# A change to a kernel

A Trainium2 kernel in raw Bass. Each change is traced through the code before it is run; then its result is given, and at the end why.

## The inputs

From the reference program:

~~~python
kernel_name = 'mk_flamingo_gated_d4_seqx_r8_15da02'
~~~

The reference program's inputs, by name, type and shape:

~~~text
x: float32 [4, 256, 256]
ctx_512: float32 [4, 256, 64]
g_xattn: float32 [4]
g_ffn: float32 [4]
L0_xattn_W_k: float32 [64, 64]
L0_xattn_b_k: float32 [64]
L0_xattn_ln_gamma: float32 [256]
L0_xattn_ln_beta: float32 [256]
L0_ffn_router_w: float32 [256, 64]
L0_ffn_router_bias: float32 [64]
L0_ffn_wg: float32 [64, 256, 64]
L0_ffn_wu: float32 [64, 256, 64]
L0_ffn_wd: float32 [64, 64, 256]
L0_ffn_swg: float32 [2, 256, 256]
L0_ffn_swu: float32 [2, 256, 256]
L0_ffn_swd: float32 [2, 256, 256]
L1_ffn_ln1_w: float32 [256]
L1_ffn_ln2_w: float32 [256]
L1_ffn_Wq: float32 [256, 256]
L1_ffn_Wk: float32 [256, 256]
L1_ffn_Wv: float32 [256, 256]
L1_ffn_Wo: float32 [256, 256]
L1_ffn_A: float32 [256, 16]
L1_ffn_B: float32 [16, 1024]
L1_ffn_W_in_base: float32 [1024, 256]
L1_ffn_W_up_base: float32 [1024, 256]
L1_ffn_W_down: float32 [256, 1024]
L2_xattn_W: float32 [1, 128]
L2_xattn_b: float32 [1]
L2_ffn_w1: float32 [1024, 256]
L2_ffn_b1: float32 [1024]
L2_ffn_ln_g: float32 [1024]
L2_ffn_ln_b: float32 [1024]
L2_ffn_w2: float32 [256, 1024]
L2_ffn_b2: float32 [256]
L3_xattn_Wc: float32 [256, 256]
L3_xattn_bc: float32 [256]
L3_ffn_gamma: float32 [256]
L3_ffn_beta: float32 [256]
L3_ffn_mu: float32 [256, 16, 128]
L3_ffn_scale: float32 [1]
L3_ffn_W1: float32 [16, 256, 64]
L3_ffn_b1: float32 [16, 64]
L3_ffn_W2: float32 [16, 64, 256]
L3_ffn_b2: float32 [16, 256]
~~~

## The kernel

This version passes the check below. Parts that the changes do not touch are left out, as marked.

~~~python
from collections import namedtuple
from contextlib import ExitStack
import numpy as np
import concourse.bass as bass
from concourse import mybir
P = 128
ALU = mybir.AluOpType
ACT = mybir.ActivationFunctionType
F32 = mybir.dt.float32
FR = mybir.dt.float32r
BF16 = mybir.dt.bfloat16
I32 = mybir.dt.int32
AX = mybir.AxisListType.X
B, N, D = 4, 256, 256
NT = N // P
DC = D // P
CD = 64
E, F = 64, 64
TOPK = 4
PAIRS = E // 2 + 4
F1 = 1024
R = 16
SE, SS, SH = 16, 128, 64
SLOTS = SE * SS
MASKED = -1e30
BIG = 3e38
ROUND = 1.5 * 2.0 ** 23
TOKENS = B * N
T0 = 2 * NT
HALVES = TOKENS // 512
ATTENTIONS = {"l1x": (32, 4, 8, False), "l1f": (16, 1, 16, True), "l3x": (16, 4, 16, False)}
K_SLOTS = ((0, 1, 4), ((2, 0), (5, 0), (3, 1)))
Q_SLOTS = ((0, 2, 5), ((1, 0), (4, 0), (3, 2)))
GROUPS = {"A": [("l1x", b, g) for b in range(B) for g in range(4)] + [("l1f", b, g) for b in range(B) for g in range(2)],
          "C": [("l3x", b, g) for b in range(B) for g in range(2)]}
FIRST = {(L, b): min(s for s, (l, c, _) in enumerate(groups) if (l, c) == (L, b))
# ... lines 37 to 42 stand in the diff
    return sum(tiles_of(L) for L, _, _ in GROUPS[stream][:s])
def bank_uses(stream):
    at = []
    for s, (L, b, g) in enumerate(GROUPS[stream]):
        at.append((s - 1, 2, 0, ("m", s)))
        at.append((s - 3, 3, 1, ("q", s, 0)))
        if L != "l1x":
            at.append((s - 3, 6, 1, ("q", s, 1)))
        if L == "l1f" or g == 0:
            at.append((s - 3, 5, 2, ("k", s, 0)))
            if L != "l3x":
                at.append((s - 3, 7, 2, ("k", s, 1)))
# ... lines 55 to 63 stand in the diff
    return {key: n for n, (_, _, _, key) in enumerate(sorted(at))}
USES = {stream: bank_uses(stream) for stream in GROUPS}
def maxima_landed(stream, s):
    return 16 * sum(2 if GROUPS[stream][n][0] == "l1x" else 1 for n in range(s % 2, s + 1, 2))
STAGES = (
    ("p0", "xT_ps", "xT", "kvT_ps", "kv_ps", "kvT", "kv", "xn", "oT_ps", "sim_ps", "l0_ln_done", "l0_exp",
     "router_ps", "router_max", "router_exp", "comb", "comb_ps", "comb_high"),
    ("q_parts", "kx_parts", "kf_parts", "made", "left0", "left1", "q_scores", "maxed", "max_parts", "landed0",
     "landed1", "scores", "probs", "pv", "vx", "vf", "xn_made", "ln_x", "key_ones", "at_done", "l1f_xn", "l1f_in", "atT_ps", "atT",
     "mod_ps", "modT", "mh", "ffn_up", "ffn_silu", "ffn_gu", "ffn_down", "ffn_out", "mu_squares", "mu_products",
     "mu_parts", "mu_partsT_ps", "mu_partsT", "mu_spread", "mu_normed", "l3f_xl", "l3f_rs", "l3f_xT_ps", "l3f_xT",
     "logits_ps", "logits_out", "logits_max", "row_parts", "row_partsT_ps", "row_partsT", "row_max_all", "row_max_read",
     "logitsT_ps", "slots_max", "lT_less_max", "combine", "slot_parts", "slot_partsT_ps", "slot_partsT", "slot_max_all",
     "logits_less_max", "dispatch", "proj_ps", "proj_out", "ones_columns", "soft_up", "soft_pre", "soft_hidden",
     "slot_sums_ps", "slot_sums", "gathered_ps", "gathered", "soft_out",
     "c_turned", "cT2", "sj_ps", "si", "l2_sig", "l2_norm", "l2_xn", "l2_mean", "l2_xc", "l2_r1", "l2_q1", "q1T_ps",
     "q1T", "l2_up", "l2_pre", "l2_silu", "l2_gelu", "l2_stats", "l2_norm2", "l2_z", "l2_zg", "l2_ln", "l2_sq", "l2_r2",
     "l2_q2", "q2T_ps", "q2T", "l2_down", "l2_rows", "l2_bias_row", "l2_bias"),
    ("",) * 24 + ("pick_ready", "weights_high", "weights_split", "downs_split", "gate_made", "up_made", "gate_used",
                  "hidden_full", "hidden_high", "hidden_made", "up_used", "weight_made", "hidden_used", "experts_out", "y_rows",
                  "xs_updated", "abs_sums", "abs_total", "ternary", "prep_made", "prep_done", "wa_made"))
L2_BANKS = ((4, 5, 6), (3, 4, 5))
Q2T_USE, DOWN_USE = (9, 10, 12, 14), (11, 13, 15, 16)
L2_FREED = ([("q1T", 1)] + [("l2_pre", n + 1) for n in range(8)] +
            [("q2T", 1), ("q2T", 2), ("l2_rows", 1), ("q2T", 3), ("l2_rows", 2), ("q2T", 4), ("l2_rows", 3), ("l2_rows", 4)])
L2_TOTAL = {"q1T": 1, "l2_pre": 8, "q2T": 4, "l2_rows": 4}
X_TURNED_AT = (7, 0)
LOGITS_AT = ((7, 2), (7, 4), (7, 6), (7, 7), (8, 0), (8, 2), (8, 5), (8, 6))
LOGITS_OUT_AT = ((7, 3), (7, 5), (7, 7), (8, 0), (8, 1), (8, 3), (8, 6), (8, 7))
LOGITS_MAX_AT = ((7, 5), (7, 7), (8, 0), (8, 1), (8, 2), (8, 5), (8, 6), (8, 7))
class Steps:
    def __init__(self, eng, sem):
        self.eng, self.sem, self.n = eng, sem, 0
    def __call__(self, *instructions):
        for ins in instructions:
            ins.then_inc(self.sem, 1)
        self.n += len(instructions)
        self.eng.wait_ge(self.sem, self.n)
def flamingo(nc, I, out):
    with ExitStack() as ctx:
        sems, batch_sems = {}, []
        def once(name):
            if name in STAGES[2]:
                return S(name)
            if name not in sems:
                sems[name] = ctx.enter_context(nc.semaphore(name))
            return sems[name]
        def S(name):
            for names in STAGES:
                if name in names:
                    name = f"of_stage{names.index(name)}"
            if name not in sems:
                sems[name] = ctx.enter_context(nc.semaphore(name))
                batch_sems.append(sems[name])
            return sems[name]
        top = [(nc.sbuf_base + 63) // 64 * 64]
        high = [0]
        def sb(name, shape, dt=F32):
            size = int(np.prod(shape[1:])) * (2 if dt == BF16 else 4)
            t = nc.alloc_sbuf_tensor_at(name, list(shape), dt, offset=top[0])
            top[0] += (size + 31) // 32 * 32
            high[0] = max(high[0], top[0])
            return t
        bank = [ctx.enter_context(nc.psum_tensor(f"bank{k}", [P, 512], F32)) for k in range(8)]
        bankb = [k[:, :].bitcast(BF16) for k in bank]
        xs = sb("xs", [P, B * NT, D])
        ctxs = sb("ctxs", [P, B * NT, CD])
        ident = sb("ident", [P, P])
        identb = sb("identb", [P, P], BF16)
# ... lines 133 to 344 left out
        def key_operand(L, b, s, h, rows, keys):
            if L == "l1x":
# ... lines 347 to 350 left out
        def value_operand(L, b, ti, h):
            if L == "l1x":
# ... lines 353 to 396 left out
        def _(sp):
# ... lines 398 to 464 left out
            def maxima_to_rows(stream, s):
# ... lines 466 to 468 left out
                if L == "l1x":
# ... lines 470 to 508 left out
        def _(pe):
# ... lines 510 to 764 left out
            def attention(stream):
# ... lines 766 to 777 left out
                def turn_queries(s, m):
# ... lines 779 to 782 left out
                    if L == "l1x":
# ... lines 784 to 796 left out
                def turn_keys(s, m):
# ... lines 798 to 801 left out
                    for j in range(4):
                        for i in range(NT):
                            dst = slice(j * N + i * P, j * N + (i + 1) * P)
                            if L == "l1x":
# ... lines 806 to 812 left out
                def by_query(s, k):
# ... lines 814 to 816 left out
                    if k == 0:
                        has_left(("q", s, 0))
                        if L == "l1f" or g == 0:
                            has_left(("k", s, 0))
                            if L == "l1x":
                                has_left(("k", s, 1))
                    if L != "l1x" and k == (1 if L == "l1f" else 2):
# ... lines 824 to 843 left out
                    else:
                        i, j = k // 4, k % 4
                        for f in range(2):
                            if L == "l1x":
# ... lines 848 to 861 left out
                def by_key(s, k):
# ... lines 863 to 888 left out
                    else:
                        ti, j = k // 4, k % 4
                        if L == "l1x":
# ... lines 892 to 916 left out
                                          stop=False, skip_group_check=True)
                            else:
                                last = mm(to[strip, e * N + P:(e + 1) * N], v, t.prob[4 + h // 4][:, h % 4 * P:(h % 4 + 1) * P],
                                          start=False, stop=True, skip_group_check=True)
                    last.then_inc(S("pv"), 1)
                def rows_again(s):
                    pe.wait_ge(S("oT"), s + 1)
                    to, _ = take(("o", s))
                    for e in range(2):
                        for i in range(NT):
                            last = pe.transpose(to[:, (2 * e + i) * P:(2 * e + i + 1) * P],
                                                t.otr[:, s % 2, e * N + i * P:e * N + (i + 1) * P], ident[:, :])
                    last.then_inc(S("made"), 1)
                def turn_rows(b, which):
                    pe.wait_ge(S("l1f_in"), 2 * b + which + 1)
                    to, _ = take(("t", b, which))
                    four_transposes(pe, to, (tmp, qr)[which], ident[:, :]).then_inc(S("made"), 1)
                def queries_and_keys(b, i, cc):
                    if i == 0 and cc == 0:
                        has_left(("t", b, 0))
                    if cc == 0:
                        take(("qk", b, i))
                    _, to, _ = of_use(stream, ("qk", b, i))
                    last = mm(to[:, :], xT[:, cc, i * P:(i + 1) * P], wqkvT[:, cc, 0:512], start=cc == 0, stop=cc == 1)
                    if cc == 1:
                        last.then_inc(S("made"), 1)
                def values(b, i):
                    if i == 0:
                        take(("v", b))
                    _, to, _ = of_use(stream, ("v", b))
                    for cc in range(DC):
                        last = mm(to[:, i * D:(i + 1) * D], xT[:, cc, i * P:(i + 1) * P], wqkvT[:, cc, 512:768],
                                  start=cc == 0, stop=cc == 1)
                    if i == 1:
                        last.then_inc(S("made"), 1)
                def turn_attended(b):
                    pe.wait_ge(S("at_done"), 2 * b + 2)
                    to, _ = take(("at", b))
                    four_transposes(pe, to, at_c[:, b % 2, :, :], ident[:, :]).then_inc(S("made"), 1)
                def project(b):
                    has_left(("at", b))
                    to, _ = take(("proj", b))
                    for i in range(NT):
                        for cc in range(DC):
                            last = mm(to[:, i * D:(i + 1) * D], atTc[:, cc, i * P:(i + 1) * P], wcT[:, cc, :],
                                      start=cc == 0, stop=cc == 1)
                    last.then_inc(S("made"), 1)
                there = USES[stream]
                S_ = len(groups)
                inside = lambda s: 0 <= s < S_
                for sl in range(-3, S_ + (1 if stream == "A" else 2)):
                    for k in range(8):
                        if inside(sl) and k < tiles_of(groups[sl][0]):
                            by_key(sl, k)
                        if k == 1 and inside(sl - 1):
                            weighted(sl - 1, 1)
                        if k == 5 and inside(sl):
                            weighted(sl, 0)
                        if k == 2 and inside(sl + 1):
                            turn_maxima(sl + 1)
                        if k == 3 and inside(sl + 3):
                            turn_queries(sl + 3, 0)
                        if k == 6 and ("q", sl + 3, 1) in there:
                            turn_queries(sl + 3, 1)
                        if k == 5 and ("k", sl + 3, 0) in there:
                            turn_keys(sl + 3, 0)
                        if k == 7 and ("k", sl + 3, 1) in there:
                            turn_keys(sl + 3, 1)
                        if k == 4 and inside(sl - 1):
# ... lines 986 to 1006 stand in the diff
                                    turn_attended(b)
                                if (sl, k) == (e + 2, 3):
                                    project(b)
                        if inside(sl + 2) and k < tiles_of(groups[sl + 2][0]):
                            by_query(sl + 2, k)
                        if stream == "C":
                            if (sl, k) == (-3, 7):
                                turn_inputs(1)
                                for i in range(T0):
                                    l2_up(1, i)
                            if (sl, k) == (-1, 7):
                                l2_last(1)
                            if (sl, k) == X_TURNED_AT:
                                turn_x(0)
                            if (sl, k) in LOGITS_AT:
                                logits(0, LOGITS_AT.index((sl, k)))
                            if (sl, k) == (9, 1):
                                turn_row_maxima(0)
                            if (sl, k) == (9, 2):
                                spread_row_maxima(0)
                assert used[0] == len(there) - 1
                for r in (used[0] - 1, used[0]):
                    pe.wait_ge(S(f"left{r % 2}"), r // 2 + 1)
            attention("A")
            pe.wait_ge(S("at_done"), 2 * B)
            end_of_batch(pe)
            pe.wait_ge(once("batch_cleared"), B // 2 + 1)
            for h in range(HALVES):
                for cc in range(DC):
                    for i in range(T0):
                        last = pe.transpose(bank[2 * h + cc][:, i * P:(i + 1) * P],
                                            at_f[:, 2 * h + i // NT, i % NT, cc * P:(cc + 1) * P], ident[:, :])
                    last.then_inc(S("atT_ps"), 1)
            for h in range(HALVES):
                for cc in range(DC):
                    mm(bank[4 + h][0:R, :], am[:, cc, :], hT[:, cc, h * 512:(h + 1) * 512], start=cc == 0, stop=cc == 1)
            for h in range(HALVES):
                pe.wait_ge(S("atT"), 2 * h + 2)
                for cc in range(DC):
                    last = mm(bank[6 + h][0:R, :], wa[:, cc, :], atT[:, cc, h * 512:(h + 1) * 512], start=cc == 0, stop=cc == 1)
                last.then_inc(S("mod_ps"), 1)
            for h in range(HALVES):
                pe.wait_ge(S("modT"), h + 1)
                for i in range(T0):
                    last = pe.transpose(bank[6 + h][0:CD, i * P:(i + 1) * P], ctxs[:, T0 * h + i, :], ident[:, :])
                last.then_inc(S("c_turned"), 1)
            for h in range(HALVES):
                pe.wait_ge(S("cT2"), h + 1)
                pe.wait_ge(S("mh"), h + 1)
                mm(bank[4 + h][:, :], l2wj[:, :], cT8[:, h * 512:(h + 1) * 512], start=True, stop=True).then_inc(S("sj_ps"), 1)
            def gate_and_up(h, f):
                n, fs, tok = 8 * h + f, slice(f * P, (f + 1) * P), slice(h * 512, (h + 1) * 512)
                if n >= 2:
                    pe.wait_ge(S("ffn_gu"), n - 1)
                g, u = bank[2 * (n % 2)], bank[2 * (n % 2) + 1]
                for cc in range(DC):
                    mm(g[:, :], winT[:, cc, fs], hT[:, cc, tok], start=cc == 0, stop=False)
                for cc in range(DC):
                    mm(u[:, :], wupT[:, cc, fs], hT[:, cc, tok], start=cc == 0, stop=cc == 1)
                pe.wait_ge(S("mh"), h + 1)
                mm(g[:, :], bm[:, fs], mh[:, tok], start=False, stop=True).then_inc(S("ffn_up"), 1)
            def down(h, i):
                n = T0 * h + i
                if n == 0:
                    pe.wait_ge(S("l2_sig"), 2 * T0)
                elif n == T0:
                    pe.wait_ge(S("ffn_gu"), 2 * F1 // P)
                if n % T0 >= 2:
                    pe.wait_ge(S("ffn_out"), n - 1)
# ... lines 1076 to 1216 left out
        def _(act):
# ... lines 1218 to 1302 left out
            def sums_out(b):
                act.wait_ge(S("slot_sums_ps"), b + 1)
                copy(sT[:, :], bank[6][:, 0:N]).then_inc(S("slot_sums"), 1)
            def hidden_soft(b, ch):
                h = hs[:, 4 * ch:4 * ch + 4, :]
                act.wait_ge(S("soft_pre"), 4 * b + ch + 1)
                act.activation(h, h, ACT.Gelu).then_inc(S("soft_hidden"), 1)
            def gathered(b, g):
                act.wait_ge(S("gathered_ps"), 4 * b + g + 1)
                copy(aT[:, 2 * g:2 * g + 2, :], bank[g % 2][:, :].rearrange("p (q t) -> p q t", q=2)).then_inc(S("gathered"), 1)
            def attention(stream):
                groups, t = GROUPS[stream], ROOM[stream]
                def leaves(key, out_, view, rows=slice(0, P)):
                    r, full, half = of_use(stream, key)
                    act.wait_ge(S("made"), r + 1)
                    copy(out_, view(full, half)).then_inc(S(f"left{r % 2}"), 1)
                def norm(b):
                    if b >= 2:
                        act.wait_ge(S("q_parts"), LAST[groups[0][0], b - 2] + 1)
                    for i in range(NT):
                        n = NT * b + i
                        last = act.activation(t.xn[:, b % 2, i, :], xs[:, n, :], ACT.Identity, bias=nmx[:, n:n + 1],
                                              scale=rsx[:, n:n + 1])
                    last.then_inc(S("xn_made"), 1)
                def queries(s, m):
                    if groups[s][0] == "l1x":
                        leaves(("q", s, 0), t.qT[:, s % 4, 0:4, :], lambda full, half: half[:, :])
                    else:
                        leaves(("q", s, m), t.qT[0:96, s % 4, 4 * m:4 * m + 4, :], lambda full, half: half[0:96, :])
                def maxima(s):
                    if s >= 2:
                        act.wait_ge(S(f"landed{s % 2}"), maxima_landed(stream, s - 2))
                    leaves(("m", s), t.mT[:, s % 2, :], lambda full, half: half[0:24, 0:N])
                def exps(s, k):
                    L, b, g = groups[s]
                    n = tiles_before(stream, s) + k
                    act.wait_ge(S("scores"), n + 1)
                    if s > 0:
                        act.wait_ge(S("pv"), 2 * (s - 1) + k // 4 + 1)
                    act.activation(t.prob[k][:, :], bank[3 + n % 2][:, :], ACT.Exp).then_inc(S("probs"), 1)
                def results(s):
                    act.wait_ge(S("pv"), 2 * s + 2)
                    if s >= 2:
                        act.wait_ge(S("made"), of_use(stream, ("o", s - 2))[0] + 1)
                    copy(t.otr[:, s % 2, :], bank[5][:, :]).then_inc(S("oT"), 1)
                S_ = len(groups)
                inside = lambda s: 0 <= s < S_
                act.wait_ge(S("ln_x"), 1)
                norm(0)
                if stream == "C":
                    norm(1)
                    l2_first_quantised(1)
                for sl in range(-3, S_ + 2):
                    for k in range(8):
                        if inside(sl) and k < tiles_of(groups[sl][0]):
                            exps(sl, k)
                        if stream == "A" and k == 0 and inside(sl + 5) and groups[sl + 5][0] == "l1x" and groups[sl + 5][2] == 0:
                            norm(groups[sl + 5][1])
                        if stream == "C" and k == 0 and inside(sl + 4) and groups[sl + 4][1] >= 2 and groups[sl + 4][2] == 0:
                            if groups[sl + 4][1] == 2:
                                act.wait_ge(S("ln_x"), 2)
                            norm(groups[sl + 4][1])
                        if k == 2 and inside(sl - 1):
                            results(sl - 1)
                        if k == 3 and inside(sl + 1):
                            maxima(sl + 1)
                        if k == 4 and inside(sl + 3):
                            queries(sl + 3, 0)
                        if k == 7 and inside(sl + 3) and groups[sl + 3][0] == "l1f":
# ... lines 1372 to 1386 stand in the diff
                            elif (sl, k) == (LAST["l3x", b] + 2, 0):
                                if b > 0:
                                    act.wait_ge(S("made"), of_use(stream, ("proj", b - 1))[0] + 1)
                                leaves(("at", b), atTc[:, :, :], lambda full, half: full[:, :])
                        if stream == "C":
                            if (sl, k) == (-3, 7):
                                l2_inputs_turned(1)
                                for i in range(T0):
                                    l2_silu(1, i)
                            if (sl, k) == (-2, 6):
                                for i in range(T0):
                                    l2_gelu(1, i)
                            if (sl, k) == (-1, 7):
                                for i in range(T0):
                                    l2_square(1, i)
                                for i in range(T0):
                                    l2_second_quantised(1, i)
                                for i in range(T0):
                                    l2_hidden_turned(1, i)
                            if (sl, k) == (X_TURNED_AT[0], X_TURNED_AT[1] + 1):
                                x_turned(0)
                            if (sl, k) in LOGITS_OUT_AT:
                                logits_out(0, LOGITS_OUT_AT.index((sl, k)))
                            if (sl, k) == (9, 1):
                                row_maxima_turned(0)
            act.wait_ge(once("prepared"), 1)
            attention("A")
            end_of_batch(act)
            act.wait_ge(once("batch_cleared"), B // 2 + 1)
            for h in range(HALVES):
                for cc in range(DC):
                    act.wait_ge(S("atT_ps"), 2 * h + cc + 1)
                    copy(atT[:, cc, h * 512:(h + 1) * 512], bank[2 * h + cc][:, :]).then_inc(S("atT"), 1)
            for h in range(HALVES):
                act.wait_ge(S("mod_ps"), h + 1)
                act.activation(modT[:, h * 512:(h + 1) * 512], bank[6 + h][0:R, :], ACT.Tanh).then_inc(S("modT"), 1)
            for h in range(HALVES):
                act.wait_ge(S("c_turned"), h + 1)
                copy(cT8[:, h * 512:(h + 1) * 512], bank[6 + h][0:CD, :]).then_inc(S("cT2"), 1)
            act.wait_ge(S("si"), 1)
            for h in range(HALVES):
                act.wait_ge(S("sj_ps"), h + 1)
                for i in range(T0):
                    act.activation(sig[h][:, i, :], bank[4 + h][:, i // NT * N:(i // NT + 1) * N], ACT.Sigmoid,
                                   bias=l2v[:, T0 * h + i:T0 * h + i + 1]).then_inc(S("l2_sig"), 1)
            def gate_silu(h, f):
                n = 8 * h + f
                act.wait_ge(S("ffn_up"), n + 1)
                if n >= 2:
                    act.wait_ge(S("ffn_gu"), n - 1)
                act.activation(sgf[n % 2][:, :], bank[2 * (n % 2)][:, :], ACT.Silu).then_inc(S("ffn_silu"), 1)
            def l2_normed(h):
                act.wait_ge(S("l2_norm"), h + 1)
                for i in range(T0):
                    act.activation(xn2[h][:, i, :], l2_rows_of(h, i), ACT.Identity, bias=l2v[:, 12 + i:13 + i],
                                   scale=l2v[:, 8 + i:9 + i]).then_inc(S("l2_xn"), 1)
            def l2_centred(h):
                act.wait_ge(S("l2_mean"), h + 1)
                for i in range(T0):
                    act.activation(xn2[h][:, i, :], l2_rows_of(h, i), ACT.Identity, bias=l2v[:, 16 + i:17 + i])\
                        .then_inc(S("l2_xc"), 1)
            def l2_first_quantised(h):
                for i in range(T0):
                    act.wait_ge(S("l2_r1"), T0 * h + i + 1)
                    act.activation(q1[:, i, :], xn2[h][:, i, :], ACT.Identity, bias=l2v[:, 56:57]).then_inc(S("l2_q1"), 1)
            def l2_inputs_turned(h):
                act.wait_ge(S("q1T_ps"), h + 1)
                copy(q1T[:, :, :], of_l2(h, 0)[1][:, :].rearrange("p (c t) -> p c t", c=DC)).then_inc(S("q1T"), 1)
            def l2_silu(h, i):
# ... lines 1456 to 1531 left out
        def _(dve):
# ... lines 1533 to 1744 left out
            def attention(step, stream):
# ... lines 1746 to 1750 left out
                def operands(s, key):
# ... lines 1752 to 1756 left out
                    elif L == "l1x":
                        out_, rows = kTx[:, b % 2, place, :], slice(0, P)
                        last = LAST[L, b - 2] if b >= 2 else -1
# ... lines 1760 to 1768 left out
                def max_of(s, k):
# ... lines 1770 to 1776 left out
                    else:
                        i, j = (1, k - 2) if L == "l1f" else (k // 4, k % 4)
                        if L == "l1x":
# ... lines 1780 to 1783 left out
                def results(s):
                    L, b, g = groups[s]
                    HD = ATTENTIONS[L][2]
                    at = at_x if L == "l1x" else at_f[:, b, :, :] if L == "l1f" else at_c[:, b % 2, :, :]
                    r, full, _ = of_use(stream, ("o", s))
                    dve.wait_ge(S("made"), r + 1)
                    step(V.reciprocal(t.rc[:, :], full[:, :].rearrange("p (k d) -> p k d", d=32)[:, :, HD]))
                    if L == "l1x":
                        o = full[:, :].rearrange("p (f i v e d) -> p f i v e d", f=2, i=NT, v=2, e=2)
                        w = t.rc[:, :].rearrange("p (f i v e) -> p f i v e", f=2, i=NT, v=2)
                        step(*[tt(at[:, i, 64 * g:64 * g + 64].rearrange("p (v f e d) -> p f v e d", v=2, f=2, e=2)[:, f],
                                  o[:, f, i, :, :, 0:HD], w[:, f, i, :, :].unsqueeze(3).broadcast_to([P, 2, 2, HD]), ALU.mult)
                               for i in range(NT) for f in range(2)])
                    else:
                        o = full[:, :].rearrange("p (e i j d) -> p e i j d", e=2, i=NT, j=4)
                        w = t.rc[:, :].rearrange("p (e i j) -> p e i j", e=2, i=NT)
                        step(*[tt(at[:, i, 128 * g:128 * g + 128].rearrange("p (j e d) -> p e j d", e=2, d=HD),
                                  o[:, :, i, :, 0:HD], w[:, :, i, :].unsqueeze(3).broadcast_to([P, 2, 4, HD]), ALU.mult)
                               for i in range(NT)])
                    dve.sem_inc(S(f"left{r % 2}"), 1)
                    if L != "l1x":
                        dve.sem_inc(S("at_done"), 1)
                def between(b, n):
                    rows = xs[:, NT * b:NT * b + NT, :]
                    if n == 0:
                        step(*[stt(out=rows[:, i, :], in0=at_x[:, i, :], scalar=gates[:, 1:2], in1=rows[:, i, :],
                                   op0=ALU.mult, op1=ALU.add) for i in range(NT)])
                        step(*[V.bn_stats(bn[:, i, :], rows[:, i, :]) for i in range(NT)])
                    elif n == 1:
                        step(*[V.bn_aggr(mv[:, i, :], bn[:, i, :]) for i in range(NT)])
                        step(*[ts(ve[:, NT * k:NT * k + NT], mv[:, 0:NT, 1], m, a, ALU.mult, ALU.add)
                               for k, (m, a) in enumerate(((1.0, 1e-5), (1.0 + 1e-6, 1e-6 * 1e-5)))])
                        rsqrt_seed(step, rs[:, 0:4], ve[:, 0:4])
                    elif n < 5:
                        rsqrt_turn(step, rs[:, 0:4], ve[:, 0:4])
                    elif n == 5:
                        if b > 0:
                            dve.wait_ge(S("l1f_in"), 2 * b)
                        step(*[ts(xnf[:, i, :], rows[:, i, :], mv[:, i, 0:1], rs[:, NT + i:NT + i + 1], ALU.subtract, ALU.mult)
                               for i in range(NT)])
                        dve.sem_inc(S("l1f_xn"), 1)
                    elif n == 6:
                        step(*[ts(xno[:, i, :], rows[:, i, :], mv[:, i, 0:1], rs[:, i:i + 1], ALU.subtract, ALU.mult)
                               for i in range(NT)])
                    else:
                        step(*[stt(out=rows[:, i, :], in0=xno[:, i, :], scalar=gates[:, 5:6], in1=rows[:, i, :],
                                   op0=ALU.mult, op1=ALU.add) for i in range(NT)])
                def add_projected(b):
                    rows = xs[:, NT * b:NT * b + NT, :]
                    r, full, _ = of_use(stream, ("proj", b))
                    step(*[stt(out=rows[:, i, :], in0=rowsD["L3_xattn_bc"][:, :], scalar=gates[:, 3:4], in1=rows[:, i, :],
                               op0=ALU.mult, op1=ALU.add) for i in range(NT)])
                    dve.wait_ge(S("made"), r + 1)
                    step(*[stt(out=rows[:, i, :], in0=full[:, i * D:(i + 1) * D], scalar=gates[:, 3:4], in1=rows[:, i, :],
                               op0=ALU.mult, op1=ALU.add) for i in range(NT)])
                    dve.sem_inc(S(f"left{r % 2}"), 1)
                S_, there = len(groups), USES[stream]
                inside = lambda s: 0 <= s < S_
                for sl in range(-3, S_ + 2):
                    for k in range(8):
                        if inside(sl + 2) and k < tiles_of(groups[sl + 2][0]):
                            max_of(sl + 2, k)
                        if k == 4 and inside(sl - 1):
                            results(sl - 1)
                        if k == 5 and ("k", sl + 3, 0) in there:
                            operands(sl + 3, ("k", sl + 3, 0))
                        if k == 7 and ("k", sl + 3, 1) in there:
                            operands(sl + 3, ("k", sl + 3, 1))
                        if k == 7 and inside(sl + 3) and groups[sl + 3][0] == "l3x":
                            operands(sl + 3, ("q", sl + 3, 1))
                        for b in range(B):
                            if stream == "A":
                                e = LAST["l1x", b]
                                if sl == e + 1 and k >= 6:
# ... lines 1858 to 1868 stand in the diff
                                                  full[:, :].rearrange("p (i h d) -> p i h d", i=NT, d=16))\
                                        .then_inc(S(f"left{r % 2}"), 1)
                                    dve.wait_ge(S(f"left{r % 2}"), r // 2 + 1)
                                    dve.sem_inc(S("vf"), 1)
                            elif (sl, k) == (LAST["l3x", b] + 2, 4):
                                add_projected(b)
                        if stream == "C":
                            if (sl, k) == (-3, 7):
                                for i in range(T0):
                                    l2_pre(1, i)
                            if (sl, k) == (-1, 7):
                                for i in range(T0):
                                    l2_stats(1, i)
                                l2_norm2(1)
                                l2_shift(1)
                                l2_round_hidden(1)
                                l2_add(1)
                                stats_of(step, 0.25, range(T0, 2 * T0))
                                dve.sem_inc(S("ln_x"), 1)
                            if (sl, k) == (6, 5):
                                norm_tokens(step, 0)
                            if (sl, k) in LOGITS_MAX_AT:
                                logits_max(0, LOGITS_MAX_AT.index((sl, k)))
                            if (sl, k) == (8, 7):
                                row_max_parts(step, 0)
                            if (sl, k) == (9, 3):
                                row_max_read(step, 0)
            step = Steps(dve, S("dve_step"))
            attention(step, "A")
            end_of_batch(dve)
            dve.wait_ge(once("batch_cleared"), B // 2 + 1)
            step = Steps(dve, S("dve_step"))
            step(*[V.tensor_tensor_reduce(out=sgf[0][:, i * CD:(i + 1) * CD], in0=ctxs[:, i, :], in1=l2wi[:, :], scale=1.0,
                                          scalar=0.0, op0=ALU.mult, op1=ALU.add, accum_out=l2v[:, i:i + 1])
                   for i in range(2 * T0)])
            step(ts(l2v[:, 0:8], l2v[:, 0:8], l2b[:, 0:1], None, ALU.add), V.memset(l2v[:, 56:57], -ROUND),
                 ts(rowsD["L2_ffn_b2"][:, :], rowsD["L2_ffn_b2"][:, :], gates[:, 6:7], None, ALU.mult))
            dve.sem_inc(S("si"), 1)
            dve.sem_inc(S("l2_bias_row"), 1)
            for h in range(HALVES):
                dve.wait_ge(S("modT"), h + 1)
                tok = slice(h * 512, (h + 1) * 512)
                stt(out=mh[:, tok], in0=modT[:, tok], scalar=0.1, in1=bank[4 + h][0:R, :], op0=ALU.mult, op1=ALU.mult)\
                    .then_inc(S("mh"), 1)
            def hidden(h, f):
                n = 8 * h + f
                dve.wait_ge(S("ffn_silu"), n + 1)
                tt(gu[:, h, f, :], bank[2 * (n % 2) + 1][:, :], sgf[n % 2][:, :], ALU.mult).then_inc(S("ffn_gu"), 1)
            def add_down(h, i):
                dve.wait_ge(S("ffn_down"), T0 * h + i + 1)
                row = xs[:, T0 * h + i, :]
                stt(out=row, in0=bank[(4, 0)[h] + i % 2][:, 0:D], scalar=gates[:, 5:6], in1=row,
                    op0=ALU.mult, op1=ALU.add).then_inc(S("ffn_out"), 1)
            def slot_norms():
                dve.wait_ge(S("mu_products"), 1)
                step(V.tensor_copy(cmx[:, :], bank[6][:, 0:SE]))
                rsqrt(step, rbc[:, 0:SE], cmx[:, :])
                step(tt(cmx[:, :], cmx[:, :], rbc[:, 0:SE], ALU.mult))
                step(ts(cmx[:, :], cmx[:, :], 1e-12, None, ALU.max))
                step(V.reciprocal(rbc[:, 0:SE], cmx[:, :]))
                three_parts(step, [mst[:, 0, k, 0:SE] for k in range(3)], rbc[:, 0:SE], cmr[:, 0:SE])
                dve.sem_inc(S("mu_parts"), 1)
            def scale_slots(ch):
                dve.wait_ge(S("mu_spread"), ch + 1)
                m = mun[:, :, ch * 512:(ch + 1) * 512]
                tt(m, m, bank[6 + ch % 2][:, :].unsqueeze(1).broadcast_to([P, DC, 512]), ALU.mult).then_inc(S("mu_normed"), 1)
            tiles = range(T0)
            def l2_scores(h):
                dve.wait_ge(S("l2_sig"), T0 * (h + 1))
# ... lines 1938 to 2094 left out
        def _(pool):
# ... lines 2096 to 2168 left out
            def attention(step, stream):
# ... lines 2170 to 2184 left out
                def keys(s):
                    L, b, g = groups[s]
                    if b > 0:
                        pool.wait_ge(S("made"), of_use(stream, ("k", FIRST[L, b - 1], 1 if L == "l1x" else 0))[0] + 1)
                    c = ctxs[:, NT * b:NT * b + NT, :]
                    if L == "l1x":
# ... lines 2191 to 2196 left out
                def values(s):
                    L, b, g = groups[s]
                    if b >= 2:
                        pool.wait_ge(S("pv"), 2 * LAST[L, b - 2] + 2)
                    c = ctxs[:, NT * b:NT * b + NT, :]
                    if L == "l1x":
                        step(G.tensor_copy(vstx[:, b % 2, :, 0:72].rearrange("p i (h d) -> p i h d", d=9)[:, :, :, 0:8],
                                           c.rearrange("p i (h d) -> p i h d", d=8)))
                    else:
                        step(G.tensor_copy(vstc[:, b % 2, :, 0:68].rearrange("p i (h d) -> p i h d", d=17)[:, :, :, 0:16],
                                           c.rearrange("p i (h d) -> p i h d", d=16)))
                    pool.sem_inc(S("vx"), 1)
                def queries(s):
                    L, b, g = groups[s]
                    if s >= 2:
                        pool.wait_ge(S("made"), of_use(stream, ("q", s - 2, 0 if groups[s - 2][0] == "l1x" else 1))[0] + 1)
                    if L != "l1f" and g == 0:
                        pool.wait_ge(S("xn_made"), b + 1)
                    if L == "l1x":
                        six_parts(t.qst[:, s % 2, :].rearrange("p (i h s d) -> p s i h d", i=NT, h=8, s=8),
                                  t.xn[:, b % 2, :, 64 * g:64 * g + 64].rearrange("p i (h d) -> p i h d", d=8), Q_SLOTS)
                    else:
                        src = t.xn[:, b % 2] if L == "l3x" else qkf[:, b % 2, :, 0:D]
                        if L == "l1f" and g == 0:
                            for i in range(NT):
                                r, _, _ = of_use(stream, ("qk", b, i))
# ... lines 2223 to 2233 left out
                def max_parts(s):
# ... lines 2235 to 2237 left out
                    halves = 2 if groups[s][0] == "l1x" else 1
# ... lines 2239 to 2257 left out
                for sl in range(-4, S_ + 1):
# ... lines 2259 to 2265 left out
                    if inside(sl + 1) and groups[sl + 1][0] != "l1f" and groups[sl + 1][2] == 0:
                        values(sl + 1)
# ... lines 2268 to 2277 left out
                    if stream == "A":
                        for b in range(B):
                            if sl == LAST["l1x", b] + 2:
# ... lines 2281 to 2324 left out
~~~

## The check

Each version is built for the chip and then run in the instruction-level simulator with its race detector on. The run must end, and the outputs must be finite and agree with the reference within bounds. A version can fail by a data race, a semaphore race, a deadlock, NaN or inf, wrong values, a read of memory that it has not written, or a refusal by the build. The simulator fills memory that was never written with NaN and refuses most reads of bytes that still belong to an earlier tile.

## Change 1, to the kernel above

~~~diff
--- before.py
+++ after.py
@@ -37,6 +37,21 @@
          for groups in GROUPS.values() for L, b, _ in groups}
 LAST = {(L, b): max(s for s, (l, c, _) in enumerate(groups) if (l, c) == (L, b))
         for groups in GROUPS.values() for L, b, _ in groups}
+Between = namedtuple("Between", "t0 t0_out t1 t1_out qk0 qk0_out qk1 qk1_out v v_out")
+def between_at(b):
+    e = LAST["l1x", b]
+    if b == B - 1:
+        return Between(t0=(e + 2, 6), t0_out=(e + 2, 7), t1=(e + 2, 7), t1_out=(e + 3, 0), qk0=((e + 3, 0), (e + 3, 1)),
+                       qk0_out=(e + 3, 1), qk1=((e + 3, 5), (e + 3, 5)), qk1_out=(e + 3, 5), v=((e + 4, 0), (e + 4, 1)),
+                       v_out=(e + 4, 1))
+    if b == B - 2:
+        return Between(t0=(e + 3, 0), t0_out=(e + 3, 1), t1=(e + 3, 1), t1_out=(e + 3, 2), qk0=((e + 4, 0), (e + 4, 1)),
+                       qk0_out=(e + 4, 1), qk1=((e + 5, 0), (e + 5, 1)), qk1_out=(e + 5, 2), v=((e + 6, 0), (e + 6, 1)),
+                       v_out=(e + 6, 1))
+    return Between(t0=(e + 3, 0), t0_out=(e + 3, 1), t1=(e + 3, 1), t1_out=(e + 3, 2), qk0=((e + 3, 5), (e + 3, 6)),
+                   qk0_out=(e + 3, 7), qk1=((e + 4, 0), (e + 4, 1)), qk1_out=(e + 4, 2), v=((e + 4, 5), (e + 4, 6)),
+                   v_out=(e + 4, 7))
+BETWEEN = [between_at(b) for b in range(B)]
 def tiles_of(L):
     return 6 if ATTENTIONS[L][3] else 8
 def tiles_before(stream, s):
@@ -55,9 +70,9 @@
         at.append((s + 1, 4, 3, ("o", s)))
     for b in range(B):
         if stream == "A":
-            e = LAST["l1x", b]
-            at += [(e + 2, 6, 4, ("t", b, 0)), (e + 2, 7, 4, ("t", b, 1)), (e + 3, 0, 4, ("qk", b, 0)),
-                   (e + 3, 5, 4, ("qk", b, 1)), (e + 4, 0, 4, ("v", b))]
+            w = BETWEEN[b]
+            at += [(*w.t0, 4, ("t", b, 0)), (*w.t1, 4, ("t", b, 1)), (*w.qk0[0], 4, ("qk", b, 0)),
+                   (*w.qk1[0], 4, ("qk", b, 1)), (*w.v[0], 4, ("v", b))]
         else:
             e = LAST["l3x", b]
             at += [(e + 1, 7, 4, ("at", b)), (e + 2, 3, 4, ("proj", b))]
@@ -986,21 +1001,20 @@
                             rows_again(sl - 1)
                         for b in range(B):
                             if stream == "A":
-                                e = LAST["l1x", b]
-                                if (sl, k) == (e + 2, 6):
+                                w = BETWEEN[b]
+                                if (sl, k) == w.t0:
                                     turn_rows(b, 0)
-                                if (sl, k) == (e + 2, 7):
+                                if (sl, k) == w.t1:
                                     turn_rows(b, 1)
-                                if sl == e + 3 and k < 2:
-                                    queries_and_keys(b, 0, k)
-                                if (sl, k) == (e + 3, 5):
-                                    queries_and_keys(b, 1, 0)
-                                    if b >= 2:
-                                        queries_and_keys(b, 1, 1)
-                                if (sl, k) == (e + 3, 6) and b < 2:
-                                    queries_and_keys(b, 1, 1)
-                                if sl == e + 4 and k < 2:
-                                    values(b, k)
+                                for cc in range(DC):
+                                    if (sl, k) == w.qk0[cc]:
+                                        queries_and_keys(b, 0, cc)
+                                for cc in range(DC):
+                                    if (sl, k) == w.qk1[cc]:
+                                        queries_and_keys(b, 1, cc)
+                                for i in range(NT):
+                                    if (sl, k) == w.v[i]:
+                                        values(b, i)
                             else:
                                 e = LAST["l3x", b]
                                 if (sl, k) == (e + 1, 7):
@@ -1372,15 +1386,15 @@
                             queries(sl + 3, 1)
                         for b in range(B):
                             if stream == "A":
-                                e = LAST["l1x", b]
-                                if (sl, k) == (e + 2, 7):
+                                w = BETWEEN[b]
+                                if (sl, k) == w.t0_out:
                                     if b > 0:
                                         act.wait_ge(S("made"), of_use(stream, ("v", b - 1))[0] + 1)
                                     leaves(("t", b, 0), xT[:, :, :], lambda full, half: full[:, :])
-                                if (sl, k) == (e + 3, 0):
+                                if (sl, k) == w.t1_out:
                                     leaves(("t", b, 1), hT[:, :, b * N:(b + 1) * N],
                                            lambda full, half: full[:, :].rearrange("p (c t) -> p c t", c=DC))
-                                if (sl, k) == (e + 3, 1):
+                                if (sl, k) == w.qk0_out:
                                     if b >= 2:
                                         act.wait_ge(S("kf_parts"), 2 * (b - 2) + 2)
                                     leaves(("qk", b, 0), qkf[:, b % 2, 0, :], lambda full, half: full[:, :])
@@ -1858,11 +1872,11 @@
                                     between(b, k - 6)
                                 if sl == e + 2 and k < 6:
                                     between(b, k + 2)
-                                if (sl, k) == (e + 3, 6 if b < 2 else 5):
+                                if (sl, k) == BETWEEN[b].qk1_out:
                                     if b >= 2:
                                         dve.wait_ge(S("kf_parts"), 2 * (b - 2) + 2)
                                     leaves(("qk", b, 1), qkf[:, b % 2, 1, :], lambda full, half: full[:, :])
-                                if (sl, k) == (e + 4, 1):
+                                if (sl, k) == BETWEEN[b].v_out:
                                     r, full, _ = of_use(stream, ("v", b))
                                     dve.wait_ge(S("made"), r + 1)
                                     V.tensor_copy(vstf[:, b, :, 0:272].rearrange("p i (h d) -> p i h d", d=17)[:, :, :, 0:16],
~~~

### Trace

1. Hunks in order.
 - Hunk 1 adds `Between`, `between_at`, `BETWEEN`: slot positions for the work between l1x and l1f of batch b.
 - Hunk 2 makes `bank_uses` take the keys ("t",b,0/1), ("qk",b,0/1), ("v",b) from that table; the use numbers r, and so bank, `made` and `left0`/`left1` values, change.
 - Hunk 3 (PE) places `turn_rows`, `queries_and_keys`, `values` from the table.
 - Hunk 4 (ACT) moves the copies to `xT`, `hT` and `qkf[..,0,..]`.
 - Hunk 5 (DVE) moves the copies to `qkf[..,1,..]` and `vstf`.
 No buffer, shape or semaphore is new.

2. Numbers. Stream A has l1x at s=0..15 and l1f at s=16..23. `LAST["l1x",b]` = 3, 7, 11, 15.
 - b=0: t0 (6,0), t1 (6,1), qk0 (6,5)/(6,6), qk1 (7,0)/(7,1), v (7,5)/(7,6). Before, these began at (5,6), (5,7), (6,0), (6,5), (7,0).
 - b=1: the same plus 4 slots.
 - b=2: t0 (14,0), t1 (14,1), qk0 (15,0)/(15,1), qk1 (16,0)/(16,1), v (17,0)/(17,1).
 - b=3: t0 (17,6), t1 (17,7), qk0 (18,0)/(18,1), qk1 (18,5) twice, v (19,0)/(19,1). These equal the old positions.

3. Does the PE issue order still equal the sorted order of `bank_uses`? In each k the PE does maxima, queries, keys, `rows_again`, then the `for b` loop, matching orders 0 to 4. Two order-4 entries at one (sl,k) would sort by key: none coincide (batch 2's v is (17,0), batch 3's t0 is (17,6)). The number of entries is unchanged, so `assert used[0] == len(there) - 1` still counts right.

4. Can another use be taken between a `take` and its `made` increment? `queries_and_keys` takes at cc=0 and increments at cc=1; `values` likewise with i. The pairs (k=0,k=1) have no other entry at k=1. The pairs (k=5,k=6) occur at sl=6, 7, 10, 11. There sl+3 = 9, 10, 13, 14 are l1x groups with g≠0, so `("q", s, 1)` at k=6 does not exist and neither do the k keys. Nothing intervenes. For b=3 both cc fall in (18,5). `made` stays in use order.

5. Is every bank released in time, with alternating banks? The parity counters imply that use r needs use r-2 left; the body of `take` is left out, but `left{r % 2}` with `r // 2 + 1` shows the form. Trip sl=6:
 - Uses are k0(8) at (5,5), k1(8) at (5,7), t0 (6,0), t1 (6,1), m(7) (6,2), q(9) (6,3), o(5) (6,4), qk0 (6,5).
 - t0 needs k0(8), left by DVE at (5,5). t1 needs k1(8), left by DVE at (5,7), after `max_of(7,7)`, whose scores PE issued in (5,7).
 - m(7) needs t0, left by ACT at (6,1) after `exps(6,1)`, whose scores PE issued at the start of (6,1).
 - q(9) needs t1, left by ACT at (6,2) after `results(5)`. That waits `pv` 12, which `weighted(5,1)` gives at PE (6,1).
 - o(5) needs m(7) from ACT (6,3); qk0 needs q(9) from ACT (6,4).
 Every wait points to an earlier PE position.

6. Trip sl=7: qk1 (7,0) needs o(5), left by DVE (6,4). m(8) (7,2) needs qk0 from ACT (6,7). q(10) (7,3) needs qk1 from DVE (7,2), after `max_of(9,2)`, fed by PE (7,2). v (7,5) needs q(10) from ACT (7,4). In sl=8, q(11) at k=3 needs v from DVE (7,7). b=1 repeats this. No cycle.

7. Trip sl=14, where l1f keys crowd in.
 - t0 needs q(16,1), left by ACT (13,7). t1 needs k(16,1), left by DVE (13,7). m(15) needs t0 from ACT (14,1); q(17,0) needs t1 from ACT (14,2).
 - qk0 (15,0) needs q(17,1) from ACT (14,7). q(18,0) (15,3) needs qk0 from ACT (15,1).
 - qk1 (16,0) and v (17,0) follow q(18,1) and q(19,1) in the same way. q(19,0) (16,3) needs qk1 from DVE (16,2); q(20,0) (17,3) needs v from DVE (17,1).
 Closed.

8. Is batch 2 now too late for its readers? Pool `queries(20)` waits for qk(2,0) and qk(2,1), and PE turns them at (17,3); the data land by DVE (16,2). Pool could block on it before producing maxima parts that DVE (16,2) depends on through PE. The Pool loop's order is partly left out. The printed table still settles the comparison: batch 3 starts at s=22, its qk1 leaves at (18,5), which is (s-4,5). Batch 2 starts at s=20 and leaves at (s-4,2), earlier in the same pattern of l1f slots. qk0 is at (s-5,1) against (s-4,1). So batch 2 asks no more of Pool than the unchanged batch 3. v at (s-3,1) equals batch 3's.

9. Is `xT` overwritten early? ACT waits `of_use(stream, ("v", b - 1))[0] + 1` on `made` before t0. For b=3 at (17,7), v of batch 2 is done at PE (17,1), before t0 at (17,6). For b=2, v of batch 1 ends at (11,6). The wait orders the data and cannot block. PE reads `xT` only after `has_left(("t", b, 0))`; ACT's t0 copies precede qk0 in all four batches.

10. `qkf[:, b % 2]`: batch 2 overwrites batch 0's half after `kf_parts` reaches 2, as before. ACT moves from (14,1) to (15,1) and DVE from (14,5) to (16,2), both later, so this wait is easier to meet and orders the same accesses. Batch 3 waits for 4 at unchanged places.

11. `tmp` and `qr` are read by `turn_rows` slightly later for b=0..2. Pool refills them for the next batch at sl = e+2 = 9, 13, 17, after the transposes at (6,1), (10,1), (14,1). Pool's own guard is in lines left out. `pe.wait_ge(S("l1f_in"), 2 * b + which + 1)` still guards the read side.

12. `vstf`: DVE waits `made`, copies, waits its own `left`, then raises `vf`; batch order 0..3 holds at (7,7), (11,7), (17,1), (19,1). `weighted(16)` starts at slot 16, `weighted(20)` at slot 20. At (17,1) DVE also runs `between(3,3)`, independent of v. For the b=3 copy at (18,5), `operands` for k(21,0) comes first, matching the PE order.

13. Names: PE and ACT no longer set `e` on stream A; the remaining use in PE's stream C sets its own. DVE keeps `e`. `BETWEEN` is built after `LAST` and before `USES`. No operand shape or engine changes, so legality is unaffected.

14. Weighing: all moves are consistent across PE, ACT, DVE and the use numbering. The riskiest access is batch 2's delayed qk1, closed by the later relative position of batch 3, `qk1_out=(e + 3, 5)`. The doubt left is in Pool's unprinted waits. The forecast is a pass.

Verdict before the run: it passes the check (chance of passing: 90 in 100).

### Result

The version passed the check. It also gave the right result on a Trainium2 chip.

## Why change 1 passed

A near version deadlocked:

~~~text
DeadlockException: Deadlock detected!
simulate(): machine quiescent with 46 timeline(s) still parked — deadlock:
  core 0 I-12063: parked on SemWait { wait: SyncWait { sync_type: semaphore, id: 135, ant_name: Some("of_stage3"), wait_mode: sem_ge_imm, wait_value: Some(83), wait_reg: None }, receive_overhead_ns: 35 }
  core 0 I-2848: parked on SemWait { wait: SyncWait { sync_type: semaphore, id: 116, ant_name: Some("of_stage4"), wait_mode: sem_ge_imm, wait_value: Some(41), wait_reg: None }, receive_overhead_ns: 29 }
[cut]
~~~

From that version to this one:

~~~diff
--- before.py
+++ after.py
@@ -45,4 +45,8 @@
                        qk0_out=(e + 3, 1), qk1=((e + 3, 5), (e + 3, 5)), qk1_out=(e + 3, 5), v=((e + 4, 0), (e + 4, 1)),
                        v_out=(e + 4, 1))
+    if b == B - 2:
+        return Between(t0=(e + 3, 0), t0_out=(e + 3, 1), t1=(e + 3, 1), t1_out=(e + 3, 2), qk0=((e + 4, 0), (e + 4, 1)),
+                       qk0_out=(e + 4, 1), qk1=((e + 5, 0), (e + 5, 1)), qk1_out=(e + 5, 2), v=((e + 6, 0), (e + 6, 1)),
+                       v_out=(e + 6, 1))
     return Between(t0=(e + 3, 0), t0_out=(e + 3, 1), t1=(e + 3, 1), t1_out=(e + 3, 2), qk0=((e + 3, 5), (e + 3, 6)),
                    qk0_out=(e + 3, 7), qk1=((e + 4, 0), (e + 4, 1)), qk1_out=(e + 4, 2), v=((e + 4, 5), (e + 4, 6)),
~~~

The fragile place is batch 2, whose work falls in slots where l1f groups turn queries and keys. Without the `B - 2` branch its v takes a bank at (15,5) and DVE copies it at (15,7). The entries order as v, `("q", 18, 1)`, `("k", 18, 1)`: uses 80, 81, 82. At (15,7) PE must see use 80 left before it can take use 82. DVE, in the same trip, runs `operands(sl + 3, ("k", sl + 3, 1))` before the v copy, so it waits for use 82 to be made. Each waits for the other.

The message fits exactly. `made` is `of_stage3` and 83 is 82 + 1; `left0` is `of_stage4` and 41 is 80 // 2 + 1. That I-2848 is PE is likely; the message names no engine, so which one I-12063 is stays open.

The branch sets `v=((e + 6, 0), (e + 6, 1))` and `v_out=(e + 6, 1)`: v leaves at (17,1), before DVE waits for a later use that needs its bank. Batches 0 and 1 keep `(e + 4, 7)` safely, because groups 10 and 14 have no keys to turn at (7,7) and (11,7). The deciding rule comes from the code: two alternating banks, and each engine's program order.

The trace in hindsight. The forecast was right. Steps 4 and 7 decided it: step 4 found no keys to turn beside batches 0 and 1, and step 7 put batch 2's v at (17,0), left by DVE at (17,1), ahead of q(20,0). The trace did not name the DVE order, `operands` before the v copy, that makes `(e + 4, 7)` fatal for batch 2. Step 5 inferred the body of `take`; the message's 41 and 83 agree with that inference. Steps 8 and 11 rested on left-out Pool lines; the result settles that the Pool waits cause no deadlock and no race in the simulator run.

To carry over. When uses of two alternating banks move, list the uses in order and check that no engine, in program order, waits for use r to be made before it releases use r-2; do this separately for each batch, as the neighbouring groups differ.
